# A change to a kernel

A Trainium2 kernel in raw Bass. Each change is traced through the code before it is run; then its result is given, and at the end why.

## The inputs

From the reference program:

~~~python
kernel_name = 'mk_xattn_seq_d2_seqx_r8_9a1179'
~~~

The reference program's inputs, by name, type and shape:

~~~text
x: float32 [4, 256, 256]
ctx_1024: float32 [4, 1601, 128]
mask_BxS2_bk0: bool [4, 1601]
L0_xattn_ln_q_g: float32 [256]
L0_xattn_ln_q_b: float32 [256]
L0_xattn_Wq: float32 [256, 1024]
L0_xattn_Wkv: float32 [128, 2048]
L0_xattn_Wo: float32 [1024, 256]
L0_xattn_attn_gate: float32 [1]
L0_xattn_ln_ff_g: float32 [256]
L0_xattn_ln_ff_b: float32 [256]
L0_xattn_W1: float32 [256, 1024]
L0_xattn_W2: float32 [1024, 256]
L0_xattn_ff_gate: float32 [1]
L1_xattn_W_mem: float32 [256, 128]
L1_xattn_W_gate: float32 [256, 512]
L1_xattn_b_gate: float32 [256]
L1_xattn_norm_w: float32 [256]
~~~

## The kernel

This version passes the check below. Parts that the changes do not touch are left out, as marked.

~~~python
import concourse.bass as bass
from concourse import mybir
from contextlib import ExitStack
F32 = mybir.dt.float32
F32R = mybir.dt.float32r
U8 = mybir.dt.uint8
ACT = mybir.ActivationFunctionType
ALU = mybir.AluOpType
AX = mybir.AxisListType
P = 128
BIG = 2.0 ** 100
RECIPROCAL_PARTS = 4
PAIRS = 8
KEY_GROUPS = 7
SCORE_STEPS = 8
AHEAD = {"S": PAIRS, "M": PAIRS, "N": PAIRS, "R": PAIRS, "K": PAIRS, "L": PAIRS, "U": PAIRS, "A": PAIRS, "D": PAIRS, "E": PAIRS,
         "F": PAIRS, "V": PAIRS // 2, "G": PAIRS // 2, "O": 1, "H": 1, "T": 1, "B": 1, "C": 1, "Y": 1, "P": 1, "X": 1, "Z": 1,
         "W": 1, "I": 1}
FULL_EXTRAS = {2: "G.3", 3: "T.1.0 T.1.1 T.1.2", 4: "T.1.3 T.1.4", 5: "W.1", 6: "G.4", 7: "G.5", 9: "O.0 H.0 G.6"}
COLUMN_EXTRAS = {2: "B.1", 3: "X.1", 4: "Z.1 C.1 Y.1.0 Y.1.1 Y.1.2 Y.1.3", 5: "P.1.0 P.1.1 P.1.2 P.1.3", 7: "I.1.0 I.1.1"}
LAST_EXTRAS = {("A", 2): "s.0", ("A", 3): "s.1", ("A", 4): "s.2", ("A", 5): "n.0 n.1 n.2", ("F", 5): "z.0 z.1",
               ("R", 7): "w.0 h.0.0", ("S", 7, 6): "h.0.1 g.0.0 g.0.1", ("A", 7): "h.1.0",
               ("D", 7): "z.2 g.1.0 h.1.1 g.1.1"}
def items(words):
    return [(w[0],) + tuple(int(n) for n in w.split(".")[1:]) for w in words.split()]
def row_phase(j):
    out = [("M", j + 1, 0), ("S", j, 0), ("M", j + 1, 1)]
    for g in range(1, KEY_GROUPS):
        out += [("M", j + 1, g + 1), ("S", j, g)]
    return out
def full_phase(j):
    units = range(4) if j % 2 == 0 else range(4, KEY_GROUPS)
    n = j // 2 + 1
    out = [("N", j + 1)] + items(FULL_EXTRAS.get(j, ""))
    for c in range(4):
        out += [("K", j + 2, c), ("L", j + 2, c), ("E", j - 1, c)]
        if c < len(units):
            out.append(("V", n, units[c]))
    return out + [("F", j - 1), ("R", j + 1)]
def column_phase(j):
    return [("U", j)] + items(COLUMN_EXTRAS.get(j, "")) + [("A", j), ("D", j)]
def body_order():
# ... lines 43 to 51 stand in the diff
    return early + others[:cut] + behind_scores + others[cut:]
def cross_attention_kernel(nc, x, media, media_mask, ln_q_g, ln_q_b, Wq, Wkv, Wo, attn_gate,
                           ln_ff_g, ln_ff_b, W1, W2, ff_gate, W_mem, W_gate, b_gate, norm_w, out):
    BATCH, TOK, DIM = x.shape
    KEYS, MED = media.shape[1:]
    INNER = Wq.shape[1]
# ... lines 58 to 60 left out
    DT = DIM // P
    FT = FF // P
    KT = -(-KEYS // P)
    TAIL = KEYS - (KT - 1) * P
    GROUPS = -(-KT // 2)
    KPAD = KEYS + KEYS % 2
    assert QT == 2 and DT == 2 and MED == P and TOK == 256 and KT % 2 == 1
    CHUNKS = [(0, 402), (402, 802), (802, 1202), (1202, KPAD)]
    NCH = len(CHUNKS)
    REAL_CHUNKS = [(c0, min(c1, KEYS)) for c0, c1 in CHUNKS]
    LN_EPS, RMS_EPS = 1e-5, 1e-6
# ... lines 72 to 77 stand in the diff
    BODY = body_order()
    FIRST = first_order(BODY)
    LAST = [k for i in BODY if i[1] < AHEAD[i[0]] for k in [i] + items(LAST_EXTRAS.get(i, ""))]
    assert sorted(FIRST) == sorted(i for i in BODY if i[1] >= AHEAD[i[0]])
    USES_BANK = "TWGKVRAOM"
    def side_banks():
        table, n = {}, 0
        for item in BODY:
            if item[0] == "M":
                n += n % 2
            if item[0] in USES_BANK:
                table[item] = n % ABANKS
                n += 2 if item[0] == "M" else 1
        return table
    BANK = side_banks()
    FIRST_KEYS = (3, 1, 0, 2)
    def bank_of(order, item):
        return FIRST_KEYS[item[2]] if order is FIRST and item[:2] == ("K", PAIRS) else BANK[item]
    def banks_of(order, item):
        return [bank_of(order, item) + i for i in range(2 if item[0] == "M" else 1)]
    def back(item):
        return (item[0], item[1] - AHEAD[item[0]]) + item[2:]
    def in_score_sets(order, item):
        return order is FIRST and item[0] == "M" and item[1] == PAIRS
    def occupants(order, held):
        table, held = {}, dict(held)
        for item in order:
            if item[0] in USES_BANK and not in_score_sets(order, item):
                table[item] = [held[k] for k in banks_of(order, item) if k in held]
                for k in banks_of(order, item):
                    held[k] = item
        return table, held
    IN_FIRST, held = occupants(FIRST, {})
    held = {k: back(i) for k, i in held.items()}
    IN_BODY, held_after = occupants(BODY, held)
    assert held == {k: back(i) for k, i in held_after.items()}
    IN_LAST, _ = occupants(LAST, held)
    x_v = x.rearrange("b (t p) d -> b p t d", p=P)
    out_v = out.rearrange("b (t p) d -> b p t d", p=P)
    media_full = media[:, 0:(KT - 1) * P, :].rearrange("b (t p) e -> b p t e", p=P)
    media_tail = media[:, (KT - 1) * P:KEYS, :]
    LANES = 2
    assert BATCH % LANES == 0
    with ExitStack() as ctx:
# ... lines 122 to 124 left out
        def ph(name, shape, dt=F32):
            return phase.enter_context(nc.sbuf_tensor(name, shape, dt))
        def sem(name):
            return ctx.enter_context(nc.semaphore(name))
# ... lines 129 to 133 left out
        xs = sb("xs", [P, BATCH, QT, DIM])
# ... lines 135 to 139 left out
        wk_hi, wk_lo = ph("wk_hi", [P, INNER], F32R), ph("wk_lo", [P, INNER], F32R)
        wv_hi, wv_lo = ph("wv_hi", [P, INNER], F32R), ph("wv_lo", [P, INNER], F32R)
        mt_hi, mt_lo = ph("mt_hi", [MED, KPAD], F32R), ph("mt_lo", [MED, KPAD], F32R)
        mt = ph("mt", [MED, KEYS])
        wq = ph("wq", [P, DT, INNER])
        mask8 = ph("mask8", [P, BATCH, KEYS], U8)
        k_hi, k_lo = ph("k_hi", [P, 2, KPAD], F32R), ph("k_lo", [P, 2, KPAD], F32R)
        q_hi, q_lo = ph("q_hi", [P, PAIRS, TOK], F32R), ph("q_lo", [P, PAIRS, TOK], F32R)
        maskrow = ph("maskrow", [P, KPAD], F32R)
# ... lines 149 to 155 stand in the diff
        z = ph("z", [P, QT, DIM])
        zt = ph("zt", [P, DT, TOK])
        v = ph("v", [P, 2, KT, 2 * P])
        ring = ph("ring", [P, GROUPS, 2, 2, TOK])
        raw_kv = ring[:, 0:2, :, :, :].rearrange("p g h i q -> p (g h i q)")
        acc = ph("acc", [P, 2, 2, TOK])
        mx = ph("mx", [P, QT, 2, NCH])
# ... lines 163 to 208 left out
        assert BANK["A", 6] == 0 and BANK["A", 7] == BANK["R", 7] == 3 and BANK["O", 0] == 2
# ... lines 210 to 212 left out
        ff2_psum = [aux[2], aux[3], aux[2], aux[3]]
        x2t_bank = [aux[0], aux[0], lane_bank[0][0], lane_bank[1][0]]
        gm_bank = [aux[1], aux[1], lane_bank[0][0], lane_bank[1][0]]
        PIECES = [(0, 1024), (1024, 1536), (1536, KEYS)]
        PER = {"media_in": 32,
               "t_full": TUNITS, "w_full": 1, "g_full": PAIRS // 2, "k_full": NCH * PAIRS, "v_full": GROUPS * PAIRS // 2,
# ... lines 219 to 225 stand in the diff
               "maskrow_ready": 2, "attention_step": 7,
               "acc_done": (GROUPS - 2) * PAIRS, "acc_folded": PAIRS, "acc_ready": PAIRS, "rstd_ready": 1}
        NAMES = list(PER) + """norms_in norms_psum norms_ready wk_in wv_in wq_in weights_in consts identity kv_hi kv_split
            gates_ready gate_weights_in wg_psum wg_ready wmt_ready late_weights_in ff_var ff_rstd ff_z ff_turned ff_zt ff_hidden ff_gelu ff_out x2_ready x2t_psum x2t_ready gm_psum gm_hi_ready gm_lo_ready x0_in x_in mask0_in tail_step""".split()
        LANE_NAMES = """media_in media_t_psum media_hi media_lo pad_ready
            l1_scores l1_max l1_exp pt_psum pt_act pt_dve u_psum u_ready ctx_psum ctx_ready ct_psum ct_ready gate_psum
            gate_ready fused_ready square_ready ssq_ready rms_ready out_ready out_stored""".split()
        S = {n: sem("s_" + n) for n in NAMES}
        S.update({(n, lane): sem(f"s_{n}_{lane}") for n in LANE_NAMES for lane in range(LANES)})
        TAIL_STEPS = 3 * LANES
        ROUNDS = BATCH // LANES
        def need(eng, name, it, per, k):
            if it * per + k > 0:
                eng.wait_ge(S[name], it * per + k)
        def upto(eng, name, b, k):
            if b * PER[name] + k > 0:
                eng.wait_ge(S[name], b * PER[name] + k)
        def emptied(eng, b, item):
            kind, n = item[0], item[1]
            if kind == "K":
                upto(eng, "k_lo", b, n * NCH + item[2] + 1)
            elif kind == "V":
                upto(eng, "v_in", b, n * GROUPS + item[2] + 1)
            elif kind == "M":
                upto(eng, "m_max", b, n * SCORE_STEPS + item[2] + 1)
            elif kind == "T":
                upto(eng, "mt_in", b, n * TUNITS + item[2] + 1)
            elif kind == "R":
                upto(eng, "nm_in", b, n + 1)
            elif kind == "A":
                upto(eng, "od_in", b, n + 1)
            elif kind == "W":
                upto(eng, "zt_in", b, n + 1)
            elif kind == "G":
# ... lines 260 to 262 left out
        def split_mm(dst, parts):
            for n, (a, m) in enumerate(parts):
                mm = nc.tensor.matmul(dst, a, m, start=(n == 0), stop=(n == len(parts) - 1))
            return mm
        def hidden_psum(i, half):
            return first_hidden if (i, half) == (0, 0) else score_set[0] if half else score_set[1]
        def rows_of(t):
            return P if t < KT - 1 else TAIL
        def turned(u):
            return u * TURN * P, min((u + 1) * TURN * P, KEYS)
# ... lines 273 to 284 stand in the diff
                sp.dma_start(mask8[:, i, :], media_mask[i:i + 1, :].broadcast_to([P, KEYS])).then_inc(S["x_in"], 16)
            for dst, src in (
                (gates[:, 0:1], attn_gate.rearrange("(a n) -> a n", a=1).broadcast_to([P, 1])),
                (gates[:, 1:2], ff_gate.rearrange("(a n) -> a n", a=1).broadcast_to([P, 1])),
            ):
                sp.dma_start(dst, src).then_inc(S["weights_in"], 16)
            for b in range(BATCH - 1):
                upto(sp, "t_full", b, TUNITS)
                sp.dma_start(nat0[:, 0:KT - 1, :], media_full[b + 1, :, :, :]).then_inc(S["media_in"], 16)
                sp.dma_start(nat0[0:TAIL, KT - 1, :], media_tail[b + 1, :, :]).then_inc(S["media_in"], 16)
            upto(sp, "t_full", BATCH - 1, TUNITS)
            upto(sp, "g_full", BATCH - 1, PAIRS // 2)
            upto(sp, "k_full", BATCH - 1, PAIRS * NCH)
            upto(sp, "v_full", BATCH - 1, PAIRS // 2 * GROUPS)
# ... lines 299 to 302 left out
            ):
                sp.dma_start(dst, src).then_inc(S["gate_weights_in"], 16)
# ... lines 305 to 308 left out
            ):
                sp.dma_start(dst, src).then_inc(S["late_weights_in"], 16)
            def store(it):
                for lane in range(LANES):
                    for t in range(QT):
                        need(sp, ("out_ready", lane), it, QT, t + 1)
                        sp.dma_start(out_v[it * LANES + lane, :, t, :], ress[lane][:, t, :])\
                            .then_inc(S["out_stored", lane], 16)
            for it in range(ROUNDS):
                for lane in range(LANES):
                    need(sp, ("u_psum", lane), it, 1, 0)
                    sp.dma_start(nats[lane][:, 0:KT - 1, :], media_full[it * LANES + lane, :, :, :])\
                        .then_inc(S["media_in", lane], 16)
                    sp.dma_start(nats[lane][0:TAIL, KT - 1, :], media_tail[it * LANES + lane, :, :])\
# ... lines 323 to 326 left out
            for lane in range(LANES):
                sp.wait_ge(S["out_stored", lane], 16 * QT * ROUNDS)
        @block.gpsimd
        def _(pool):
            nc.gpsimd.memset(ident[:, :], 0.0).then_inc(S["identity"], 1)
            pool.wait_ge(S["identity"], 1)
            nc.gpsimd.affine_select(out=ident[:, :], in_=ident[:, :], compare_op=ALU.not_equal, fill=1.0,
                                    base=0, pattern=[[-1, P]], channel_multiplier=1).then_inc(S["identity"], 1)
            nc.gpsimd.memset(mhalf[:, :, :], -0.5).then_inc(S["identity"], 1)
            pool.wait_ge(S["identity"], 3)
            def reciprocal_root(lane, done):
                nc.gpsimd.tensor_tensor(rstd[:, lane, :], var[:, lane, :], mhalf[:, 0, :], ALU.pow).then_inc(S[done], 1)
            def sums(b, next_batch):
                for j in range(PAIRS):
                    n0, a0 = j * GROUPS, j * (GROUPS - 2)
                    upto(pool, "p_ready", b, n0 + 2)
# ... lines 343 to 345 left out
                    for g in range(2, GROUPS - 1):
                        upto(pool, "p_ready", b, n0 + g + 1)
# ... lines 348 to 350 left out
                    if next_batch and j == 3:
                        upto(pool, "var_ready", b, 2)
                        reciprocal_root(0, "rstd_ready")
                    if not next_batch and j == 4:
                        pool.wait_ge(S["ff_var"], BATCH - 1)
                        nc.gpsimd.tensor_tensor(rstd[:, 0:BATCH - 1, :], var[:, 0:BATCH - 1, :], mhalf[:, 0:BATCH - 1, :],
# ... lines 357 to 368 stand in the diff
            sums(BATCH - 1, False)
            pool.wait_ge(S["ff_var"], BATCH)
            reciprocal_root(BATCH - 1, "ff_rstd")
            for it in range(ROUNDS):
                for lane in range(LANES):
                    need(pool, ("ssq_ready", lane), it, 1, 1)
                    reciprocal_root(lane, ("rms_ready", lane))
        @block.scalar
        def _(act):
# ... lines 378 to 390 left out
            def x2_turned(i):
                act.wait_ge(S["x2t_psum"], i + 1)
                nc.scalar.copy(zts[i][:, :, :], x2t_bank[i].rearrange("p (t q) -> p t q", t=DT))\
                    .then_inc(S["x2t_ready"], 1)
            def memory_hi(i):
                act.wait_ge(S["gm_psum"], i + 1)
                nc.scalar.activation(gms_hi[i % LANES][:, :], gm_bank[i][:, 0:TOK], ACT.Copy, scale=L1_SCALE)\
# ... lines 398 to 403 left out
            def softmax(it, lane, t):
                need(act, ("l1_max", lane), it, QT, t + 1)
                nc.scalar.activation(p1s[lane][:, t, 0:KEYS], lane_psum[lane][:, 0:KEYS], ACT.Exp,
                                     bias=l1max[lane][:, t:t + 1],
                                     accum_out=l1den[lane][:, t:t + 1]).then_inc(S["l1_exp", lane], 1)
            def probabilities_in(it, lane):
                for u in range(0, GROUPS, 2):
                    need(act, ("pt_psum", lane), it, GROUPS, u + 1)
                    r = rows_of(2 * u)
                    w = 2 if 2 * u + 1 < KT else 1
                    nc.scalar.copy(pts[lane][0:r, 2 * u:2 * u + w, :],
                                   lane_bank[lane][u % 4][0:r, 0:w * TOK].rearrange("p (t q) -> p t q", t=w))\
                        .then_inc(S["pt_act", lane], 1)
            def u_in(it, lane):
                need(act, ("u_psum", lane), it, 1, 1)
                nc.scalar.copy(uts[lane][:, :], lane_bank[lane][3][:, 0:TOK]).then_inc(S["u_ready", lane], 1)
            def context_in(it, lane):
                need(act, ("ct_psum", lane), it, 1, 1)
                nc.scalar.copy(cts[lane][:, :, :], lane_bank[lane][2].rearrange("p (t q) -> p t q", t=DT))\
                    .then_inc(S["ct_ready", lane], 1)
            def finish(it, lane):
                for t in range(QT):
                    need(act, ("fused_ready", lane), it, QT, t + 1)
                    nc.scalar.activation(squares[lane][:, t, :], fuseds[lane][:, t, :], ACT.Square,
                                         accum_out=l1sum[lane][:, t:t + 1]).then_inc(S["square_ready", lane], 1)
            def media_hi(it, lane, piece):
# ... lines 430 to 436 stand in the diff
            def attention(b, order):
                if order is FIRST:
                    act.wait_ge(S["norms_psum"], 1)
                    nc.scalar.copy(norms[:, :, :], score_set[0][:, 0:4 * DT].rearrange("p (a t) -> p a t", a=4))\
                        .then_inc(S["norms_ready"], 1)
# ... lines 442 to 461 stand in the diff
                        r = (slice(32, 64), slice(96, 128))[item[2]]
                        nc.scalar.activation(maskrow[r, 0:KEYS], inv8[r, :], ACT.Copy, scale=-BIG)\
                            .then_inc(S["maskrow_ready"], 1)
                    elif kind == "W":
                        upto(act, "w_full", b, n + 1)
                        for t in range(DT):
# ... lines 468 to 470 left out
                    elif kind == "G":
# ... lines 472 to 474 left out
                        nc.scalar.activation(q_hi[:, m:m + 2, :], bank.rearrange("p (a q) -> p a q", a=2),
                                             ACT.Copy, scale=qs[:, 0:1]).then_inc(S["q_hi"], 1)
                    elif kind == "K":
                        c0, c1 = CHUNKS[item[2]]
                        upto(act, "k_full", b, n * NCH + item[2] + 1)
                        nc.scalar.copy(k_hi[:, n % 2, c0:c1], bank[:, 0:c1 - c0]).then_inc(S["k_hi"], 1)
                    elif kind == "V":
                        u = item[2]
                        upto(act, "v_full", b, n * GROUPS + u + 1)
                        r = rows_of(2 * u)
                        w = 2 if 2 * u + 1 < KT else 1
                        nc.scalar.copy(v[0:r, n % 2, 2 * u:2 * u + w, :],
                                       bank[0:r, 0:w * 256].rearrange("p (t n) -> p t n", t=w))\
                            .then_inc(S["v_in"], 1)
                    elif kind == "R":
                        upto(act, "r_full", b, n + 1)
                        if order is LAST and n == PAIRS - 1:
                            nc.scalar.copy(wmt[:, :], wmt_psum).then_inc(S["wmt_ready"], 1)
                        nc.scalar.copy(nm[:, :], bank[:, 0:TOK]).then_inc(S["nm_in"], 1)
                    elif kind == "D":
                        upto(act, "ad_full", b, n + 1)
                        upto(act, "ot_ready", b, n)
                        nc.scalar.copy(od[:, :], aux[BANK[("A", n)]]).then_inc(S["od_in"], 1)
                    elif kind == "S":
                        g = item[2]
                        m = n * GROUPS + g
                        upto(act, "s_full", b, 2 * (m + 1))
                        if g < GROUPS - 1:
                            nc.scalar.activation(ring[:, g, :, :, :],
                                                 score_set[m % 2].rearrange("p (h i q) -> p h i q", h=2, i=2),
                                                 ACT.Exp).then_inc(S["p_ready"], 1)
                        else:
                            nc.scalar.activation(ring[0:TAIL, g, :, 0, :],
                                                 score_set[m % 2].rearrange("p (h i q) -> p h i q", h=2, i=2)
                                                 [0:TAIL, :, 0, :], ACT.Exp).then_inc(S["p_ready"], 1)
                    elif kind == "z":
                        turned_in(n)
                    elif kind == "w":
                        act.wait_ge(S["wg_psum"], 1)
                        nc.scalar.copy(wg[:, :, :], gate_psum.rearrange("p (f n) -> p f n", f=2 * DT))\
# ... lines 515 to 517 left out
            attention(-1, FIRST)
            act.wait_ge(S["weights_in"], 16 * 3)
# ... lines 520 to 563 left out
        def _(dve):
# ... lines 565 to 569 left out
            nc.vector.memset(mt_hi[:, KEYS:KPAD].bitcast(F32), 0.0)
            nc.vector.memset(mt_lo[:, KEYS:KPAD].bitcast(F32), 0.0).then_inc(S["consts"], 1)
            dve.wait_ge(S["identity"], 3)
            nc.vector.tensor_copy(identr[:, :], ident[:, :]).then_inc(S["consts"], 1)
            dve.wait_ge(S["x0_in"], 16)
# ... lines 575 to 578 left out
            def statistics(i):
                for t in range(QT):
                    last = nc.vector.bn_stats(stat[:, i, t, :], xs[:, i, t, :])
# ... lines 582 to 587 left out
            def normalised(i):
                dve.wait_ge(S["ff_rstd"], 2 if i == BATCH - 1 else 1)
                for t in range(QT):
                    last = nc.vector.tensor_scalar(zs[i][:, t, :], xs[:, i, t, :], mv[:, i, t, 0:1],
                                                   rstd[:, i, t:t + 1], ALU.subtract, ALU.mult)
                last.then_inc(S["ff_z"], 1)
            def ff_sum(i):
                dve.wait_ge(S["ff_out"], i + 1)
                for t in range(QT):
                    last = nc.vector.scalar_tensor_tensor(xs[:, i, t, :], ff2_psum[i][:, t * DIM:(t + 1) * DIM],
                                                          gates[:, 1:2], xs[:, i, t, :], ALU.mult, ALU.add)
                last.then_inc(S["x2_ready"], 1)
            def memory_lo(i):
                dve.wait_ge(S["gm_hi_ready"], i + 1)
                nc.vector.scalar_tensor_tensor(gms_lo[i % LANES][:, :], gm_bank[i][:, 0:TOK], L1_SCALE,
                                               gms_hi[i % LANES][:, :].bitcast(F32), ALU.mult, ALU.subtract)\
                    .then_inc(S["gm_lo_ready"], 1)
            def media_lo(it, lane, piece):
                c0, c1 = PIECES[piece]
                need(dve, ("media_hi", lane), it, len(PIECES), piece + 1)
                nc.vector.tensor_tensor(mts_lo[lane][:, c0:c1], lane_psum[lane][:, c0:c1],
                                        mts_hi[lane][:, c0:c1].bitcast(F32), ALU.subtract)\
                    .then_inc(S["media_lo", lane], 1)
            def maximum(it, lane, t):
                for half, (c0, c1) in enumerate(((0, 1024), (1024, KEYS))):
                    need(dve, ("l1_scores", lane), it, 2 * QT, 2 * t + half + 1)
                    last = nc.vector.reduce_max(l1top[lane][:, half:half + 1], lane_psum[lane][:, c0:c1], axis=AX.X)
                tail_step(last)
                nc.vector.tensor_scalar(l1max[lane][:, t:t + 1], l1top[lane][:, 0:1], l1top[lane][:, 1:2], -1.0,
                                        ALU.max, ALU.mult).then_inc(S["l1_max", lane], 1)
            def probabilities_in(it, lane):
                for u in range(1, GROUPS, 2):
                    need(dve, ("pt_psum", lane), it, GROUPS, u + 1)
# ... lines 621 to 623 left out
            def context(it, lane):
# ... lines 625 to 627 left out
                for t in range(QT):
                    last = nc.vector.tensor_scalar(cxs[lane][:, t, :], lane_bank[lane][1][:, t * DIM:(t + 1) * DIM],
                                                   l1rec[lane][:, t:t + 1], None, ALU.mult)
                last.then_inc(S["ctx_ready", lane], 1)
            def fuse(it, lane):
                for t in range(QT):
                    need(dve, ("gate_ready", lane), it, QT, t + 1)
                    tail_step(nc.vector.scalar_tensor_tensor(fuseds[lane][:, t, :], gate_s[lane][:, t, :], 1.0,
                                                             cxs[lane][:, t, :], ALU.add, ALU.mult))
                    nc.vector.scalar_tensor_tensor(fuseds[lane][:, t, :], fuseds[lane][:, t, :], 0.5,
                                                   xs[:, it * LANES + lane, t, :], ALU.mult, ALU.add)\
                        .then_inc(S["fused_ready", lane], 1)
            def mean_square(it, lane):
                need(dve, ("square_ready", lane), it, QT, QT)
                nc.vector.tensor_scalar(var[:, lane, :], l1sum[lane][:, :], 1.0 / DIM, RMS_EPS, ALU.mult, ALU.add)\
                    .then_inc(S["ssq_ready", lane], 1)
            def result(it, lane):
                need(dve, ("rms_ready", lane), it, 1, 1)
                need(dve, ("out_stored", lane), it, 16 * QT, 0)
                for t in range(QT):
                    nc.vector.scalar_tensor_tensor(ress[lane][:, t, :], fuseds[lane][:, t, :],
                                                   rstd[:, lane, t:t + 1], normw[:, :],
                                                   ALU.mult, ALU.mult).then_inc(S["out_ready", lane], 1)
            def attention(b, order):
                steps[0] = 0
                def step(instruction):
                    steps[0] += 1
                    instruction.then_inc(S["attention_step"], 1)
                    upto(dve, "attention_step", b, PER["attention_step"] + steps[0])
                for item in order:
                    kind, n = item[0], item[1]
                    if kind in USES_BANK:
                        bank = aux[bank_of(order, item)]
                    if kind == "X":
                        for t in range(QT):
                            last = nc.vector.bn_stats(stat[:, 0, t, :], xs[:, b + 1, t, :])
# ... lines 664 to 670 left out
                    elif kind == "Z":
                        upto(dve, "rstd_ready", b, 2)
                        for t in range(QT):
                            last = nc.vector.tensor_scalar(z[:, t, :], xs[:, b + 1, t, :], mv[:, 0, t, 0:1],
                                                           rstd[:, 0, t:t + 1], ALU.subtract, ALU.mult)
                        last.then_inc(S["z_ready"], 1)
                    elif kind == "B":
                        if order is FIRST:
                            dve.wait_ge(S["mask0_in"], 16)
                        step(nc.vector.reduce_sum(msum[:, 0:1], mask8[:, b + 1, :], axis=AX.X))
                        nc.vector.tensor_scalar(msum[:, 1:2], msum[:, 0:1], 0.5, None, ALU.is_le)
                        step(nc.vector.tensor_scalar(msum[:, 2:3], msum[:, 0:1], 1.0, None, ALU.max))
                        nc.vector.tensor_scalar(qs[:, :], msum[:, 1:2], -Q_SCALE, Q_SCALE, ALU.mult, ALU.add)\
                            .then_inc(S["qs_ready"], 1)
                        step(nc.vector.reciprocal(msum[:, 3:4], msum[:, 2:3]))
                        nc.vector.tensor_scalar(inv8[:, :], mask8[:, b + 1, :], msum[:, 1:2], 0.5, ALU.max, ALU.is_lt)\
                            .then_inc(S["inv_ready"], 1)
                    elif kind == "T":
                        c0, c1 = turned(item[2])
# ... lines 690 to 698 stand in the diff
                        c0, c1 = REAL_CHUNKS[item[2]]
                        nc.vector.scalar_tensor_tensor(mt[:, c0:c1], inv8[:, c0:c1], msum[:, 5:6], mt[:, c0:c1],
                                                       ALU.mult, ALU.add).then_inc(S["mt_mixed"], 1)
                    elif kind == "P":
                        c0, c1 = REAL_CHUNKS[item[2]]
                        upto(dve, "mt_hi", b, NCH * n + item[2] + 1)
                        nc.vector.tensor_tensor(mt_lo[:, c0:c1], mt[:, c0:c1], mt_hi[:, c0:c1].bitcast(F32),
                                                ALU.subtract).then_inc(S["mt_lo"], 1)
                    elif kind == "G":
                        upto(dve, "q_hi", b, n + 1)
                        m = 2 * n % PAIRS
                        nc.vector.scalar_tensor_tensor(q_lo[:, m:m + 2, :], bank.rearrange("p (a q) -> p a q", a=2),
                                                       qs[:, 0:1], q_hi[:, m:m + 2, :].bitcast(F32),
                                                       ALU.mult, ALU.subtract).then_inc(S["q_lo"], 1)
                    elif kind == "L":
                        c0, c1 = CHUNKS[item[2]]
                        upto(dve, "k_hi", b, n * NCH + item[2] + 1)
                        nc.vector.tensor_tensor(k_lo[:, n % 2, c0:c1], aux[bank_of(order, ("K",) + item[1:])][:, 0:c1 - c0],
                                                k_hi[:, n % 2, c0:c1].bitcast(F32), ALU.subtract)\
                            .then_inc(S["k_lo"], 1)
                    elif kind == "M":
                        c, t = divmod(item[2], QT)
                        c0, c1 = CHUNKS[c]
                        upto(dve, "m_full", b, 2 * (n * SCORE_STEPS + item[2] + 1))
                        if in_score_sets(order, item):
                            pair = score_set[item[2] % 2].rearrange("p (h n) -> p h n", h=2)
                        else:
                            pair = aux_pair[BANK[item] // 2]
                        nc.vector.tensor_reduce(mx[:, t, :, c], pair[:, :, 0:min(c1, KEYS) - c0],
                                                axis=AX.X, op=ALU.max).then_inc(S["m_max"], 1)
                    elif kind == "N":
                        upto(dve, "m_max", b, (n + 1) * SCORE_STEPS)
                        nc.vector.tensor_reduce(m4[:, :, :], mx[:, :, :, :], axis=AX.X, op=ALU.max)\
                            .then_inc(S["m4_ready"], 1)
                        upto(dve, "m4_ready", b, n + 1)
                        if order is FIRST:
                            dve.wait_ge(S["consts"], 2)
                        nc.vector.tensor_scalar(negl[:, :, :, 0:HD // 2],
                                                m4[:, :, :].unsqueeze(3).broadcast_to([P, QT, 2, HD // 2]),
                                                -1.0, None, ALU.mult).then_inc(S["negl_ready"], 1)
                    elif kind == "U":
                        upto(dve, "acc_done", b, (n + 1) * (GROUPS - 2))
                        nc.vector.tensor_tensor(acc[:, :, 0, :], acc[:, :, 0, :], acc[:, :, 1, :], ALU.add)\
                            .then_inc(S["acc_folded"], 1)
                        upto(dve, "p_ready", b, (n + 1) * GROUPS)
                        upto(dve, "acc_folded", b, n + 1)
                        nc.vector.tensor_tensor(acc[0:TAIL, :, 0, :], acc[0:TAIL, :, 0, :],
                                                ring[0:TAIL, GROUPS - 1, :, 0, :], ALU.add).then_inc(S["acc_ready"], 1)
                    elif kind == "E":
                        i, w = item[2], TOK // RECIPROCAL_PARTS
                        if i == 0:
                            upto(dve, "od_in", b, n + 1)
                        nc.vector.reciprocal(rec[:, i * w:(i + 1) * w], od[:, TOK + i * w:TOK + (i + 1) * w])\
                            .then_inc(S["rec_ready"], 1)
                    elif kind == "F":
# ... lines 754 to 756 left out
                        nc.vector.tensor_tensor(ot[:, n % PAIRS, :], od[:, 0:TOK], rec[:, :], ALU.mult)\
                            .then_inc(S["ot_ready"], 1)
                    elif kind == "H":
                        upto(dve, "o_full", b, n + 1)
                        for t in range(QT):
                            last = nc.vector.scalar_tensor_tensor(
                                xs[:, b, t, :], aux[BANK[("O", n)]][:, t * DIM:(t + 1) * DIM], gates[:, 0:1],
                                xs[:, b, t, :], ALU.mult, ALU.add)
# ... lines 765 to 770 left out
                assert steps[0] in (0, PER["attention_step"]), steps[0]
            attention(-1, FIRST)
# ... lines 773 to 779 left out
            for lane in range(LANES):
                nc.vector.memset(mts_hi[lane][:, KEYS:KPAD].bitcast(F32), 0.0)
                nc.vector.memset(mts_lo[lane][:, KEYS:KPAD].bitcast(F32), 0.0).then_inc(S["pad_ready", lane], 1)
# ... lines 783 to 822 left out
        def _(pe):
            mm = nc.tensor.matmul
            HEAD_ROWS = (slice(0, HD), slice(HD, P))
            pe.wait_ge(S["identity"], 3)
# ... lines 827 to 832 left out
            def turn_z(i):
                pe.wait_ge(S["ff_z"], i + 1)
                if i < 2:
                    upto(pe, "p_ready", BATCH - 1, (PAIRS - 1) * GROUPS - 1)
# ... lines 837 to 841 left out
            def turn_gate_weights():
                upto(pe, "p_ready", BATCH - 1, (PAIRS - 1) * GROUPS)
# ... lines 844 to 848 left out
            def hidden(i, half):
# ... lines 850 to 852 left out
                elif i == 0:
                    upto(pe, "p_ready", BATCH - 1, PAIRS * GROUPS - 1)
                elif (i, half) == (1, 0):
                    upto(pe, "p_ready", BATCH - 1, PAIRS * GROUPS)
# ... lines 857 to 876 left out
            def turn_x2(i):
# ... lines 878 to 882 left out
                transpose_tokens(x2t_bank[i], xs[:, i, :, :]).then_inc(S["x2t_psum"], 1)
# ... lines 884 to 900 left out
            def scores(it, lane, t):
# ... lines 902 to 907 left out
                hi, lo = mts_hi[lane], mts_lo[lane]
                for n, c0 in enumerate(range(0, KPAD, 512)):
                    c1 = min(c0 + 512, KPAD)
                    if t == 0 and n != 1:
                        need(pe, ("media_lo", lane), it, len(PIECES), max(n, 1))
                    last = split_mm(lane_psum[lane][:, c0:c1], [(gms_hi[lane][:, q], hi[:, c0:c1]),
                                                                (gms_hi[lane][:, q], lo[:, c0:c1]),
                                                                (gms_lo[lane][:, q], hi[:, c0:c1])])
                    if c1 in (1024, KPAD):
                        last.then_inc(S["l1_scores", lane], 1)
            def turn_probabilities(it, lane):
                need(pe, ("l1_exp", lane), it, QT, QT)
                for u in range(GROUPS):
                    if u >= 4:
                        w = u - 4
                        need(pe, *((("pt_dve", lane), it, GROUPS // 2) if w % 2 else
                                   (("pt_act", lane), it, GROUPS // 2 + 1)), w // 2 + 1)
                    for i, t in enumerate(range(2 * u, min(2 * u + 2, KT))):
# ... lines 926 to 956 left out
            def attention(b, order):
                if order is FIRST:
                    pe.wait_ge(S["norms_in"], 16 * 4)
                    nc.tensor.transpose(score_set[0][:, 0:4 * DT], normrows[:, :], ident[0:4 * DT, 0:4 * DT])\
                        .then_inc(S["norms_psum"], 1)
                held = IN_FIRST if order is FIRST else IN_BODY if order is BODY else IN_LAST
                for item in order:
                    kind, n = item[0], item[1]
                    if kind in USES_BANK:
                        bank = aux[bank_of(order, item)]
                        for previous in dict.fromkeys(held.get(item, [])):
                            emptied(pe, b, previous)
                    if kind == "T":
                        if item[2] == 0:
                            upto(pe, "media_in", b, 32 * (n + 1))
                        for i, t in enumerate(range(TURN * item[2], min(TURN * (item[2] + 1), KT))):
                            r = rows_of(t)
                            last = nc.tensor.transpose(bank[:, i * P:i * P + r], nat0[0:r, t, :], ident[0:r, 0:r])
                        last.then_inc(S["t_full"], 1)
                    elif kind == "W":
# ... lines 977 to 984 stand in the diff
                            for t in range(DT):
                                last = mm(bank[:, i * TOK:(i + 1) * TOK], wq[:, t, c0:c0 + P], zt[:, t, :],
                                          start=(t == 0), stop=(t == DT - 1))
                        last.then_inc(S["g_full"], 1)
                    elif kind == "K":
# ... lines 990 to 995 stand in the diff
                        w = slice(n % PAIRS * P, (n % PAIRS + 1) * P)
                        split_mm(bank[:, 0:c1 - c0], [(wk_hi[:, w], mt_hi[:, c0:c1]), (wk_hi[:, w], mt_lo[:, c0:c1]),
                                                      (wk_lo[:, w], mt_hi[:, c0:c1])]).then_inc(S["k_full"], 1)
                    elif kind == "V":
                        u = item[2]
                        if n == PAIRS // 2:
                            upto(pe, "mt_lo", b, NCH + min(u + 1, NCH))
                            if order is FIRST:
                                pe.wait_ge(S["kv_split"], 2)
                        m = n % (PAIRS // 2)
                        w = slice(m * 256, (m + 1) * 256)
                        for i, t in enumerate(range(2 * u, min(2 * u + 2, KT))):
                            r = rows_of(t)
                            k = slice(t * P, t * P + r)
                            last = split_mm(bank[0:r, i * 256:(i + 1) * 256],
                                            [(mt_hi[:, k], wv_hi[:, w]), (mt_hi[:, k], wv_lo[:, w]),
                                             (mt_lo[:, k], wv_hi[:, w])])
                        last.then_inc(S["v_full"], 1)
                    elif kind == "M":
                        c, t = divmod(item[2], QT)
                        c0, c1 = CHUNKS[c]
                        if t == 0:
                            upto(pe, "k_hi", b, n * NCH + c + 1)
                        if item[2] == 0:
                            upto(pe, "q_hi", b, n // 2 + 1)
                        if in_score_sets(order, item):
# ... lines 1022 to 1024 left out
                        else:
                            pair = aux_pair[BANK[item] // 2]
                        for h, rows in enumerate(HEAD_ROWS):
                            mm(pair[:, h, 0:c1 - c0], q_hi[rows, n % PAIRS, t * P:(t + 1) * P],
                               k_hi[rows, n % 2, c0:c1], start=True, stop=True).then_inc(S["m_full"], 1)
                    elif kind == "R":
# ... lines 1031 to 1034 left out
                        if order is LAST and n == PAIRS - 1:
# ... lines 1036 to 1039 left out
                    elif kind == "S":
                        g = item[2]
                        m = n * GROUPS + g
                        if g == 0:
                            upto(pe, "k_lo", b, (n + 1) * NCH)
                            upto(pe, "nm_in", b, n + 1)
                            upto(pe, "q_lo", b, n // 2 + 1)
                            if n == PAIRS:
                                upto(pe, "maskrow_ready", b, 4)
                        if order is LAST and n == PAIRS - 1 and g < 2:
                            pe.wait_ge(*((S["wg_ready"], 1) if g else (S["ff_zt"], 2)))
                        upto(pe, "p_ready", b, m - 1)
                        tiles = range(2 * g, min(2 * g + 2, KT))
                        for i, t in enumerate(tiles):
                            r = rows_of(t)
                            k = slice(t * P, t * P + r)
                            for part in range(4):
                                for h, rows in enumerate(HEAD_ROWS):
                                    keys = (maskrow[rows, k], k_hi[rows, n % 2, k], k_hi[rows, n % 2, k],
                                            k_lo[rows, n % 2, k])[part]
                                    against = (nm[rows, :], q_hi[rows, n % PAIRS, :], q_lo[rows, n % PAIRS, :],
                                               q_hi[rows, n % PAIRS, :])[part]
                                    c0 = h * 512 + i * TOK
                                    last = mm(score_set[m % 2][0:r, c0:c0 + TOK], keys, against,
                                              start=(part == 0), stop=(part == 3))
                                    if part == 3 and t == tiles[-1]:
                                        last.then_inc(S["s_full"], 1)
                    elif kind == "A":
                        if n % 2 == 0:
                            upto(pe, "v_in", b, (n // 2 + 1) * GROUPS)
                        for t in range(KT):
                            g, i = divmod(t, 2)
                            if i == 0:
                                upto(pe, "p_ready", b, n * GROUPS + g + 1)
# ... lines 1074 to 1078 left out
                    elif kind == "D":
                        upto(pe, "acc_ready", b, n + 1)
                        bank = aux[BANK[("A", n)]]
# ... lines 1082 to 1085 left out
                    elif kind == "O":
                        if order is LAST:
# ... lines 1088 to 1100 left out
            attention(-1, FIRST)
            pe.wait_ge(S["weights_in"], 16 * 3)
# ... lines 1103 to 1125 left out
            for it in range(ROUNDS):
# ... lines 1127 to 1135 left out
                for lane in range(LANES):
                    need(pe, ("pt_act", lane), it, GROUPS // 2 + 1, GROUPS // 2 + 1)
                    need(pe, ("pt_dve", lane), it, GROUPS // 2, GROUPS // 2)
# ... lines 1139 to 1178 left out
~~~

## The check

Each version is built for the chip and then run in the instruction-level simulator with its race detector on. The run must end, and the outputs must be finite and agree with the reference within bounds. A version can fail by a data race, a semaphore race, a deadlock, NaN or inf, wrong values, a read of memory that it has not written, or a refusal by the build. The simulator fills memory that was never written with NaN and refuses most reads of bytes that still belong to an earlier tile.

## Change 1, to the kernel above

~~~diff
--- before.py
+++ after.py
@@ -43,9 +43,9 @@
     return [i for j in range(2, PAIRS + 2) for i in row_phase(j) + full_phase(j) + column_phase(j)]
 def first_order(body):
     ahead = [i for i in body if i[1] >= AHEAD[i[0]]]
-    early = items("""X.1 B.1 I.1.0 T.1.0 T.1.1 Z.1 T.1.2 W.1 T.1.3 T.1.4 C.1 Y.1.0 P.1.0 Y.1.1 P.1.1 Y.1.2 P.1.2 Y.1.3 P.1.3 G.4
-                     K.8.0 K.8.1 K.8.2 K.8.3 M.8.0 M.8.1 L.8.0 M.8.2 M.8.3 L.8.1 L.8.2 L.8.3 I.1.1 V.4.0 M.8.4 V.4.1 M.8.5 V.4.2
-                     M.8.6 V.4.3 M.8.7 V.4.4 N.8 V.4.5 V.4.6 K.9.0 L.9.0 K.9.1 L.9.1 R.8 K.9.2 L.9.2 K.9.3 L.9.3""")
+    early = items("""X.1 B.1 Z.1 T.1.0 T.1.1 W.1 T.1.2 T.1.3 T.1.4 C.1 Y.1.0 Y.1.1 P.1.0 Y.1.2 P.1.1 Y.1.3 P.1.2 P.1.3 G.4
+                     K.8.0 K.8.1 K.8.2 K.8.3 M.8.0 M.8.1 L.8.0 V.4.0 M.8.2 L.8.1 V.4.1 M.8.3 L.8.2 V.4.2 M.8.4 L.8.3 V.4.3
+                     M.8.5 V.4.4 M.8.6 I.1.0 V.4.5 M.8.7 I.1.1 V.4.6 N.8 K.9.0 L.9.0 K.9.1 L.9.1 R.8 K.9.2 L.9.2 K.9.3 L.9.3""")
     behind_scores = items("G.5")
     others = [i for i in ahead if i not in early + behind_scores]
     cut = others.index(("N", PAIRS + 1))
@@ -72,6 +72,7 @@
     Q_SCALE = HD ** -0.5
     L1_SCALE = float(DIM) ** -0.5
     TURN = 3
+    W_PARTS = [(0, 256), (256, INNER)]
     TUNITS = -(-KT // TURN)
     assert (INNER // (2 * HD), GROUPS, NCH * QT, TUNITS) == (PAIRS, KEY_GROUPS, SCORE_STEPS, 5)
     ABANKS = 4
@@ -149,7 +150,6 @@
         inv8 = ph("inv8", [P, KEYS], U8)
         msum = ph("msum", [P, 6])
         part = ph("part", [P, TUNITS])
-        unread = ph("unread", [P, KEYS])
         qs = ph("qs", [P, 1])
         normrows = ph("normrows", [4 * DT, P])
         identr = ph("identr", [P, P], F32R)
@@ -219,7 +219,7 @@
                "m_full": 2 * SCORE_STEPS * PAIRS, "r_full": PAIRS, "s_full": 2 * GROUPS * PAIRS, "ad_full": PAIRS,
                "o_full": 1,
                "k_hi": NCH * PAIRS, "v_in": GROUPS * PAIRS // 2, "q_hi": PAIRS // 2, "zt_in": 1, "nm_in": PAIRS,
-               "p_ready": GROUPS * PAIRS, "od_in": PAIRS, "mt_hi": NCH, "part_in": TUNITS,
+               "p_ready": GROUPS * PAIRS, "od_in": PAIRS, "mt_hi": NCH,
                "k_lo": NCH * PAIRS, "m_max": SCORE_STEPS * PAIRS, "m4_ready": PAIRS, "negl_ready": PAIRS,
                "q_lo": PAIRS // 2, "mt_in": TUNITS, "rec_ready": RECIPROCAL_PARTS * PAIRS, "ot_ready": PAIRS,
                "x1_ready": 1, "mt_mixed": NCH, "mt_lo": NCH, "inv_ready": 1, "qs_ready": 1, "var_ready": 1, "z_ready": 1,
@@ -273,12 +273,15 @@
         block = ctx.enter_context(nc.Block())
         @block.sync
         def _(sp):
+            Wq_v = Wq.rearrange("(t p) n -> p t n", p=P)
+            sp.dma_start(xs[:, 0, :, :], x_v[0, :, :, :]).then_inc(S["x0_in"], 16)
             sp.dma_start(mask8[:, 0, :], media_mask[0:1, :].broadcast_to([P, KEYS])).then_inc(S["mask0_in"], 16)
             sp.dma_start(nat0[:, 0:KT - 1, :], media_full[0, :, :, :]).then_inc(S["media_in"], 16)
             sp.dma_start(nat0[0:TAIL, KT - 1, :], media_tail[0, :, :]).then_inc(S["media_in"], 16)
-            sp.dma_start(raw_kv[:, 0:INNER], Wkv[:, 0:INNER]).then_inc(S["wk_in"], 16)
-            sp.dma_start(wq[:, :, :], Wq.rearrange("(t p) n -> p t n", p=P)).then_inc(S["wq_in"], 16)
-            sp.dma_start(raw_kv[:, INNER:2 * INNER], Wkv[:, INNER:2 * INNER]).then_inc(S["wv_in"], 16)
+            for n, (c0, c1) in enumerate(W_PARTS):
+                sp.dma_start(raw_kv[:, c0:c1], Wkv[:, c0:c1]).then_inc(S["wk_in"], 16)
+                sp.dma_start(wq[:, :, c0:c1], Wq_v[:, :, c0:c1]).then_inc(S["wq_in"], 16)
+                sp.dma_start(raw_kv[:, INNER + c0:INNER + c1], Wkv[:, INNER + c0:INNER + c1]).then_inc(S["wv_in"], 16)
             sp.dma_start(wo[:, :, :], Wo.rearrange("(t p) n -> p t n", p=P)).then_inc(S["weights_in"], 16)
             for i in range(1, BATCH):
                 sp.dma_start(xs[:, i, :, :], x_v[i, :, :, :]).then_inc(S["x_in"], 16)
@@ -357,12 +360,15 @@
                                                 ALU.pow).then_inc(S["ff_rstd"], 1)
             upto(pool, "var_ready", 0, 1)
             reciprocal_root(0, "rstd_ready")
-            pool.wait_ge(S["wk_in"], 16)
-            nc.gpsimd.tensor_copy(wk_hi[:, :], raw_kv[:, 0:INNER]).then_inc(S["kv_hi"], 1)
-            for i, (lo, hi) in enumerate(((wk_lo, wk_hi), (wv_lo, wv_hi))):
-                pool.wait_ge(S["kv_hi"], i + 1)
-                nc.gpsimd.tensor_tensor(lo[:, :], raw_kv[:, i * INNER:(i + 1) * INNER], hi[:, :].bitcast(F32),
-                                        ALU.subtract).then_inc(S["kv_split"], 1)
+            for n, (c0, c1) in enumerate(W_PARTS):
+                for i, (name, hi, lo) in enumerate((("wk_in", wk_hi, wk_lo), ("wv_in", wv_hi, wv_lo))):
+                    raw = raw_kv[:, i * INNER + c0:i * INNER + c1]
+                    pool.wait_ge(S[name], 16 * (n + 1))
+                    if n == 0:
+                        nc.gpsimd.tensor_copy(hi[:, c0:c1], raw).then_inc(S["kv_hi"], 1)
+                    pool.wait_ge(S["kv_hi"], 2 * n + i + 1)
+                    nc.gpsimd.tensor_tensor(lo[:, c0:c1], raw, hi[:, c0:c1].bitcast(F32), ALU.subtract)\
+                        .then_inc(S["kv_split"], 1)
             sums(0, True)
             for b in range(1, BATCH - 1):
                 sums(b, True)
@@ -430,7 +436,6 @@
                 c0, c1 = PIECES[piece]
                 need(act, ("media_t_psum", lane), it, len(PIECES), piece + 1)
                 nc.scalar.copy(mts_hi[lane][:, c0:c1], lane_psum[lane][:, c0:c1]).then_inc(S["media_hi", lane], 1)
-            act.dma_start(xs[:, 0, :, :], x_v[0, :, :, :]).then_inc(S["x0_in"], 16)
             for i, row in enumerate((ln_q_g, ln_q_b, ln_ff_g, ln_ff_b)):
                 act.dma_start(normrows[i * DT:(i + 1) * DT, :], row.rearrange("(t p) -> t p", p=P))\
                     .then_inc(S["norms_in"], 16)
@@ -442,20 +447,19 @@
                     act.wait_ge(S["norms_ready"], 1)
                 for item in order:
                     kind, n = item[0], item[1]
-                    if order is FIRST and item == ("I", 1, 1):
-                        act.wait_ge(S["wv_in"], 16)
-                        nc.scalar.copy(wv_hi[:, :], raw_kv[:, INNER:2 * INNER]).then_inc(S["kv_hi"], 1)
+                    if order is FIRST and item == ("M", PAIRS, 0):
+                        c0, c1 = W_PARTS[1]
+                        act.wait_ge(S["kv_hi"], 2)
+                        act.wait_ge(S["wk_in"], 32)
+                        nc.scalar.copy(wk_hi[:, c0:c1], raw_kv[:, c0:c1]).then_inc(S["kv_hi"], 1)
+                        act.wait_ge(S["wv_in"], 32)
+                        nc.scalar.copy(wv_hi[:, c0:c1], raw_kv[:, INNER + c0:INNER + c1]).then_inc(S["kv_hi"], 1)
                     if kind in USES_BANK:
                         bank = aux[bank_of(order, item)]
                     if kind == "P":
                         c0, c1 = REAL_CHUNKS[item[2]]
                         upto(act, "mt_mixed", b, NCH * n + item[2] + 1)
                         nc.scalar.copy(mt_hi[:, c0:c1], mt[:, c0:c1]).then_inc(S["mt_hi"], 1)
-                    elif kind == "T":
-                        c0, c1 = turned(item[2])
-                        upto(act, "mt_in", b, n * TUNITS + item[2] + 1)
-                        nc.scalar.activation(unread[:, c0:c1], mt[:, c0:c1], ACT.Copy,
-                                             accum_out=part[:, item[2]:item[2] + 1]).then_inc(S["part_in"], 1)
                     elif kind == "I":
                         upto(act, "inv_ready", b, n + 1)
                         upto(act, "s_full", b, n * PER["s_full"])
@@ -690,9 +694,10 @@
                         upto(dve, "t_full", b, n * TUNITS + item[2] + 1)
                         upto(dve, "inv_ready", b, n + 1)
                         nc.vector.scalar_tensor_tensor(mt[:, c0:c1], inv8[:, c0:c1], 0.5, bank[:, 0:c1 - c0],
-                                                       ALU.is_lt, ALU.mult).then_inc(S["mt_in"], 1)
+                                                       ALU.is_lt, ALU.mult,
+                                                       accum_out=part[:, item[2]:item[2] + 1]).then_inc(S["mt_in"], 1)
                     elif kind == "C":
-                        upto(dve, "part_in", b, (n + 1) * TUNITS)
+                        upto(dve, "mt_in", b, (n + 1) * TUNITS)
                         step(nc.vector.reduce_sum(msum[:, 4:5], part[:, :], axis=AX.X))
                         step(nc.vector.tensor_scalar(msum[:, 5:6], msum[:, 4:5], msum[:, 3:4], None, ALU.mult))
                     elif kind == "Y":
@@ -977,8 +982,8 @@
                         upto(pe, "z_ready", b, n + 1)
                         transpose_tokens(bank, z).then_inc(S["w_full"], 1)
                     elif kind == "G":
-                        if order is FIRST and n == PAIRS // 2:
-                            pe.wait_ge(S["wq_in"], 16)
+                        if order is FIRST:
+                            pe.wait_ge(S["wq_in"], 16 if n == PAIRS // 2 else 32)
                         upto(pe, "zt_in", b, n // (PAIRS // 2) + 1)
                         for i in range(2):
                             c0 = (2 * n + i) % PAIRS * P
@@ -990,6 +995,8 @@
                         if order is FIRST and item == ("K", PAIRS, 0):
                             pe.wait_ge(S["consts"], 1)
                             pe.wait_ge(S["kv_split"], 1)
+                        if order is FIRST and n == PAIRS + 2:
+                            pe.wait_ge(S["kv_split"], 4)
                         if n == PAIRS:
                             upto(pe, "mt_lo", b, NCH + item[2] + 1)
                         c0, c1 = CHUNKS[item[2]]
~~~

### Trace

1. Hunks in order.
- `early` is reordered: V.4 is interleaved, and I.1.0 and I.1.1 move late.
- `W_PARTS = [(0, 256), (256, INNER)]` is new. `unread` and the `part_in` semaphore go.
- sp now loads xs[0] first. Wk, Wq and Wv load in two column parts each, on the semaphores `wk_in`, `wq_in`, `wv_in`.
- pool splits part 0 (hi and lo) and part 1 (lo only). Act copies part 1 hi at item M.8.0. `kv_hi` and `kv_split` reach 4.
- Act's T pass is dropped. DVE's T gains `accum_out=part`, and C waits on `mt_in`.
- PE: G waits `wq_in` at 16 or 32. K.10 waits `kv_split` at 4.

2. `early` order. C.1, the Y's and the P's follow T.1.0 to T.1.4. Each L.8.c follows K.8.c, and M.8.0 needs only k_hi. Y.1.c reads inv8 and mt, and its P follows it. B.1 precedes all T. The item set is unchanged in number and names: X, B, Z, five T, W, C, four Y, four P, G.4, the K/M/L/V of 8 and 4, two I, N.8, R.8, and K.9 and L.9. Bank hand-over is recomputed from the order by `occupants`, and the assert on `held == {...}` compares two walks of BODY from the state FIRST leaves. All of the last bank users come from later items in `others`, so moving the early ones does not disturb it.

3. accum_out. `scalar_tensor_tensor(... accum_out=part[:, item[2]:item[2] + 1])` then increments `mt_in`. The `part` columns 0..4 are written by T.1.0 to T.1.4. C waits `upto(dve, "mt_in", b, (n + 1) * TUNITS)`, with b=-1 and n=1 giving -5+10=5, so all five are written. One tensor input is in PSUM (bank) and inv8 is in SBUF, which the PSUM page allows. For the next batch, T's rewrite of `part` follows C's reduce on DVE, and a `step` wait sits behind that reduce. This closes. The Act reader of mt is gone, and with it a reader that needed ordering before Y.

4. `kv_hi`. Pool makes it 1 (wk part 0), waits 1, then 2 (wv part 0), and waits 2. Act runs `act.wait_ge(S["kv_hi"], 2)` before its own increments, which make 3 and 4 in Act order. Pool then waits 2*1+0+1=3 and 2*1+1+1=4. No Act increment can stand in for pool's first two, so this semaphore is clean. For progress, Act at M.8.0 waits only on pool part 0 and on the DMAs, and no pool part 0 step waits on Act: no cycle.

5. `wk_in`, `wq_in`, `wv_in`. Before, each carried one DMA and a wait for 16. Now the loop
`sp.dma_start(raw_kv[:, c0:c1], Wkv[:, c0:c1]).then_inc(S["wk_in"], 16)` runs for n=0 and n=1 with no wait between. Both DMAs are in flight together: columns 0:256 and 256:1024. Pool's first trip does `pool.wait_ge(S[name], 16 * (n + 1))`, which is 16 at n=0, of a total of 32. Can part 1's increments help meet 16?
The DMA page of the Trainium skill says that a DMA's increment arrives as up to 16 separate engine completions, that completion is not FIFO per issuing engine, and that when two DMAs in flight share one semaphore a wait for the first count can pass on the second's early completions. Nothing in sp waits between the two, so the value 16 does not identify part 0. Pool may then copy raw_kv[:, 0:256] with a piece still not landed.

6. The same applies to `wv_in` at 16 and to `pe.wait_ge(S["wq_in"], 16 if n == PAIRS // 2 else 32)` at G.4. The waits for 32 are totals and are sound. As a comparison, `media_in` is waited at 32 for a pair of loads and `norms_in` at 16*4, both of them full totals at their wait, and xs[0] and the first mask have semaphores of their own. The printed waits on the other load semaphores are therefore not partial counts. The new ones are.

7. `kv_split`. K.8.0 waits 1: wk columns 0:256 cover K.8 (0:128) and K.9 (128:256). V.4 waits 2: wv columns 0:256. K.10 uses 256:384 and waits 4. V.5 (m=1, columns 256:512) first appears in full_phase(8) after ("K", 10, 0), so PE has already waited 4. Weight reads are covered.

8. The raw bytes. `raw_kv = ring[:, 0:2, ...]`, so ring[:, 0] is all 1024 Wk columns and ring[:, 1] all Wv columns. The first write of ring is Act's exp for S.8.0. Is pool's part 1 read of raw_kv[:, 256:1024] done by then? Formerly the wait `kv_split` 2 at V.4.0 covered every pool read ahead of the scores on PE. Now that value covers part 0 only. row_phase(8), with S.8.0 to S.8.6, lies before N.9 in `others`, hence before K.10.0 and its wait for 4. S.8.0 on PE waits k_lo, nm_in, q_lo and maskrow_ready, none of them raised by pool after part 1. Act itself waits kv_hi 2 and then s_full. So no printed wait orders pool's `tensor_tensor(lo[:, 256:1024], raw, ...)` read ahead of `nc.scalar.activation(ring[:, g, :, :, :]` at g=0. That is a second fault: an unordered read and overwrite. In time pool's work will probably be done earlier, but no semaphore says so.

9. I.1.0 and I.1.1 moved late. They write maskrow from inv8, and S.8 waits for `maskrow_ready` at -2+4=2. DVE's Y reads inv8, and the next B rewrite's guard is in unseen lines that did not change. R.8 uses nm and does not read maskrow. This closes.

10. Weighing. No build refusal and no cycle appears. Two ordering faults stand. The first met is the wait for 16 on a semaphore with two DMAs in flight, at pool's first split and at G.4, true on every schedule since both DMAs are issued without a wait. The ring overwrite is a data race in the code further on, at S.8.0. The forecast is a semaphore race, with a data race as the next most likely result.

Verdict before the run: it fails with a semaphore race (chance of passing: 6 in 100).

### Result

The version failed with a semaphore race.

~~~text
SemaphoreRace: Pool (I-130) waits for semaphore $143 s_wk_in >= 16, which can be met by SP (I-56) (incremented it to 16) and also by SP (I-59) (incremented it to 32): on hardware the wait may pass after either.
~~~

## Trying a fix

Step 5 found it: I-56 and I-59 are SP's two `wk_in` loads; Pool's I-130 wait for 16 identifies neither. Steps 6 and 8 found the siblings on `wv_in` and `wq_in` and the ring overwrite. Each part needs its own semaphore, and Act must await `kv_split` 4 before S.8.0.

~~~diff
--- before.py
+++ after.py
@@ -92,5 +92,5 @@
         return table
     BANK = side_banks()
-    FIRST_KEYS = (3, 1, 0, 2)
+    FIRST_KEYS = (0, 2, 1, 3)
     def bank_of(order, item):
         return FIRST_KEYS[item[2]] if order is FIRST and item[:2] == ("K", PAIRS) else BANK[item]
@@ -226,5 +226,5 @@
                "maskrow_ready": 2, "attention_step": 7,
                "acc_done": (GROUPS - 2) * PAIRS, "acc_folded": PAIRS, "acc_ready": PAIRS, "rstd_ready": 1}
-        NAMES = list(PER) + """norms_in norms_psum norms_ready wk_in wv_in wq_in weights_in consts identity kv_hi kv_split
+        NAMES = list(PER) + """norms_in norms_psum norms_ready wk_in wv_in wq_in wk_rest_in wv_rest_in wq_rest_in weights_in consts identity kv_hi kv_split
             gates_ready gate_weights_in wg_psum wg_ready wmt_ready late_weights_in ff_var ff_rstd ff_z ff_turned ff_zt ff_hidden ff_gelu ff_out x2_ready x2t_psum x2t_ready gm_psum gm_hi_ready gm_lo_ready x0_in x_in mask0_in tail_step""".split()
         LANE_NAMES = """media_in media_t_psum media_hi media_lo pad_ready
@@ -279,8 +279,8 @@
             sp.dma_start(nat0[:, 0:KT - 1, :], media_full[0, :, :, :]).then_inc(S["media_in"], 16)
             sp.dma_start(nat0[0:TAIL, KT - 1, :], media_tail[0, :, :]).then_inc(S["media_in"], 16)
-            for n, (c0, c1) in enumerate(W_PARTS):
-                sp.dma_start(raw_kv[:, c0:c1], Wkv[:, c0:c1]).then_inc(S["wk_in"], 16)
-                sp.dma_start(wq[:, :, c0:c1], Wq_v[:, :, c0:c1]).then_inc(S["wq_in"], 16)
-                sp.dma_start(raw_kv[:, INNER + c0:INNER + c1], Wkv[:, INNER + c0:INNER + c1]).then_inc(S["wv_in"], 16)
+            for (c0, c1), end in zip(W_PARTS, ("_in", "_rest_in")):
+                sp.dma_start(raw_kv[:, c0:c1], Wkv[:, c0:c1]).then_inc(S["wk" + end], 16)
+                sp.dma_start(wq[:, :, c0:c1], Wq_v[:, :, c0:c1]).then_inc(S["wq" + end], 16)
+                sp.dma_start(raw_kv[:, INNER + c0:INNER + c1], Wkv[:, INNER + c0:INNER + c1]).then_inc(S["wv" + end], 16)
             sp.dma_start(wo[:, :, :], Wo.rearrange("(t p) n -> p t n", p=P)).then_inc(S["weights_in"], 16)
             for i in range(1, BATCH):
@@ -362,7 +362,7 @@
             reciprocal_root(0, "rstd_ready")
             for n, (c0, c1) in enumerate(W_PARTS):
-                for i, (name, hi, lo) in enumerate((("wk_in", wk_hi, wk_lo), ("wv_in", wv_hi, wv_lo))):
+                for i, (name, hi, lo) in enumerate((("wk", wk_hi, wk_lo), ("wv", wv_hi, wv_lo))):
                     raw = raw_kv[:, i * INNER + c0:i * INNER + c1]
-                    pool.wait_ge(S[name], 16 * (n + 1))
+                    pool.wait_ge(S[name + ("_rest_in" if n else "_in")], 16)
                     if n == 0:
                         nc.gpsimd.tensor_copy(hi[:, c0:c1], raw).then_inc(S["kv_hi"], 1)
@@ -451,7 +451,7 @@
                         c0, c1 = W_PARTS[1]
                         act.wait_ge(S["kv_hi"], 2)
-                        act.wait_ge(S["wk_in"], 32)
+                        act.wait_ge(S["wk_rest_in"], 16)
                         nc.scalar.copy(wk_hi[:, c0:c1], raw_kv[:, c0:c1]).then_inc(S["kv_hi"], 1)
-                        act.wait_ge(S["wv_in"], 32)
+                        act.wait_ge(S["wv_rest_in"], 16)
                         nc.scalar.copy(wv_hi[:, c0:c1], raw_kv[:, INNER + c0:INNER + c1]).then_inc(S["kv_hi"], 1)
                     if kind in USES_BANK:
@@ -504,4 +504,6 @@
                         m = n * GROUPS + g
                         upto(act, "s_full", b, 2 * (m + 1))
+                        if order is FIRST and n == PAIRS and g == 0:
+                            act.wait_ge(S["kv_split"], 4)
                         if g < GROUPS - 1:
                             nc.scalar.activation(ring[:, g, :, :, :],
@@ -984,5 +986,5 @@
                     elif kind == "G":
                         if order is FIRST:
-                            pe.wait_ge(S["wq_in"], 16 if n == PAIRS // 2 else 32)
+                            pe.wait_ge(S["wq_in" if n == PAIRS // 2 else "wq_rest_in"], 16)
                         upto(pe, "zt_in", b, n // (PAIRS // 2) + 1)
                         for i in range(2):
~~~

Each load wait becomes a full total, and Pool's raw reads precede the ring overwrite. A deadlock hidden behind the race is closed too: V.4.0 takes bank 0, held by K.8.2, so PE awaits L.8.2, while DVE first needs M.8.2, behind V.4.0 on PE. The new `FIRST_KEYS` gives banks 0 and 2 to K.8.0 and K.8.1, whose L items precede V.4.0 and V.4.1. Three more semaphores and left-out uses of the banks are the risk. Chance of passing: 82 in 100.

The patched version passed the check.

The run confirms that the wait message is gone and the check passes; the version was not run on a chip. The patch cures the fault and keeps the split loads. K.8.1 now takes bank 2, so PE's hand-over wait for G.4 comes there instead of at K.8.3; the branch of `emptied` for G is in left-out lines. PE's `kv_split` wait at K.10 is now implied through `p_ready`. No run tested the `FIRST_KEYS` or ring hunk alone.

## Why change 1 failed

The Trainium skill's page on DMA bandwidth and descriptors gives the rule: with two DMAs in flight on one semaphore, the second's early engine completions can fill the first's count. A chip could split columns not all landed (not run). Before the change each such semaphore carried one DMA. For the banks: a wait for a bank's previous user must not need work placed behind that wait. The old order put V.4.0 after every L.8.

The trace in hindsight. Step 5 decided it, with the reported semaphore and count. Recounted: 16 of 32; `kv_hi` 3 and 4; -5+10=5; -2+4=2; K.10 columns 256:384; all hold.

Step 2 trusts `occupants` with the bank hand-over, and step 10 says that no cycle appears. `occupants` only records who held a bank. With `FIRST_KEYS = (3, 1, 0, 2)`, V.4.0 follows K.8.2 in bank 0, and PE waits there for `k_lo` at -32+32+2+1=3, which is L.8.2. DVE reaches L.8.2 only after M.8.2, whose `m_full` 6 PE raises behind V.4.0. The printed code closes that cycle, though no run reported it.

Step 2 also says that the assert "compares two walks of BODY": it compares the banks held after FIRST with those held after one walk of BODY from there. It says that M.8.0 "needs only k_hi": PE waits for `q_hi` there too, which G.4, earlier in the list, raises.

Step 3 says "The Act reader of mt is gone": only the T pass went; P still runs `nc.scalar.copy(mt_hi[:, c0:c1], mt[:, c0:c1])`. Step 9 says the B guard "is in unseen lines": the B block is printed and has no wait on `maskrow_ready`; order runs through S.8's wait on it, then `s_full`, `p_ready` and U.8.

Step 8's ring overwrite holds in the printed code, but the message does not report it. The patched version lacks it: Act waits for `kv_split` 4 at S.8.0, before the first exp into `ring`.

To carry over. When one load is split into several DMAs that are in flight together, check that no wait for less than the full total uses a semaphore they share. Check also that the waits guarding the staging buffer's reuse count every part of the split. When items are reordered, look up who last held each moved item's bank, and check that the work that empties it does not wait for something placed behind that item.
